# A change to a kernel

A Trainium2 kernel in raw Bass. Each change is traced through the code before it is run; then its result is given, and at the end why.

## The inputs

From the reference program:

~~~python
kernel_name = 'mk_lm_tower_d1_tok_ids1024_r4_de65ca'
~~~

The reference program's inputs, by name, type and shape:

~~~text
x: int32 [128, 128]
L0_tok_weight: float32 [32000, 256]
L0_attn_W_qkv: float32 [256, 768]
L0_attn_qn_w: float32 [256]
L0_attn_kn_w: float32 [256]
L0_attn_W_out: float32 [256, 256]
L0_attn_b_out: float32 [256]
L0_ffn_w_gate: int32 [768, 256]
L0_ffn_w_up: int32 [768, 256]
L0_ffn_w_down: int32 [256, 768]
~~~

## The kernel

This version passes the check below. Parts that the changes do not touch are left out, as marked.

~~~python
from contextlib import ExitStack
import concourse.bass as bass
from concourse import mybir
ALU = mybir.AluOpType
ACT = mybir.ActivationFunctionType
F32 = mybir.dt.float32
F16 = mybir.dt.float16
BF16 = mybir.dt.bfloat16
I32 = mybir.dt.int32
U32 = mybir.dt.uint32
AX_X = mybir.AxisListType.X
P = 128
TILES = 2
BLOCK = 32
HEAD = 16
W_SCALE = 32.0
# ... lines 17 to 20 left out
INT8 = 127.0
EPS_LN = 1e-5
EPS_RMS = 1e-6
EPS_DEN = 1e-6
class Group:
    def __init__(self, pair, offset):
        self.pair, self.offset = pair, offset
    def plus(self, n):
        return Group(self.pair, self.offset + n)
    @property
    def slot(self):
        return self.offset % 2
    @property
    def first(self):
        return isinstance(self.pair, int) and self.offset == 0
    def past(self, n):
        return not isinstance(self.pair, int) or self.offset >= n
    def count(self, per, done=0):
        return self.pair * (2 * per) + (self.offset * per + done)
    def slot_count(self, per, done=0):
        return self.pair * per + (self.offset // 2 * per + done)
def lm_tower(nc, tokens, table, w_qkv, qn_w, kn_w, norm_cols, w_out, b_out, w_gate, w_up, w_down, out):
    N, B = tokens.shape
    VOCAB, D = table.shape
    HID = w_gate.shape[1]
    NG = B // TILES
    C = D // P
    J = HID // P
    NB = TILES * D // BLOCK
    HC = P // HEAD
    TOK = TILES * P
    HB = 3
    KVW = P + HC
    assert J % HB == 0 and N == P and D == 256 and TILES == 2 and B % TILES == 0 and HID % P == 0
    ctx = ExitStack()
    with ctx:
        def sb(name, shape, dt):
            return ctx.enter_context(nc.sbuf_tensor(name, shape, dt))
# ... lines 59 to 67 left out
        wout_h = sb("wout_h", [P, C, D], F16)
        wout_l = sb("wout_l", [P, C, D], F16)
# ... lines 70 to 80 left out
        bias_row = sb("bias_row", [P, D], F32)
# ... lines 82 to 85 left out
        minus_half = sb("minus_half", [P, TILES], F32)
        plus_half = sb("plus_half", [P, TILES], F32)
        eps_ln = sb("eps_ln", [P, TILES], F32)
# ... lines 89 to 99 left out
        h0 = sb("h0", [P, 2, TILES * D], F32)
        stats1 = sb("stats1", [P, TILES, 6], F32)
        mv1 = sb("mv1", [P, TILES, 2], F32)
        var1 = sb("var1", [P, TILES], F32)
        rstd1 = sb("rstd1", [P, TILES], F32)
        xn = sb("xn", [P, TILES * D], F32)
        x_parts = sb("x_parts", [P, 2, C, TILES, P], F16)
        x_t = sb("x_t", [P, 2 * C * TILES, P], F16)
# ... lines 108 to 113 left out
        q_sq = sb("q_sq", [P, C, TOK], F32)
        q_sum = sb("q_sum", [P, TOK], F32)
        q_var = sb("q_var", [P, TILES], F32)
        q_eps = sb("q_eps", [P, TILES], F32)
        kv = sb("kv", [P, TILES, C, KVW], F32)
        den = sb("den", [P, TILES, C, HC], F32)
        rec = sb("rec", [P, TILES, C, HC], F32)
# ... lines 121 to 126 stand in the diff
        var2 = sb("var2", [P, TILES], F32)
# ... lines 128 to 134 stand in the diff
        hid_l = sb("hid_l", [P, J, TOK], F16)
        result = sb("result", [P, 2, TILES * D], F32)
        ps_k = [ps(f"ps_k{t}", [P, 2 * D]) for t in range(TILES)]
        ps_q = ps("ps_q", [P, 2 * D])
        ps_p = ps("ps_p", [P, 2 * D])
        ps_s = ps("ps_s", [P, 2 * D])
        ps_g = [ps(f"ps_g{b}", [P, 2, TOK]) for b in range(2)]
        ps_d = ps("ps_d", [P, TILES, D])
# ... lines 143 to 156 left out
        wout_low = sem("wout_low")
# ... lines 158 to 160 left out
        seen = sem("seen")
# ... lines 162 to 171 left out
        h0_done = sem("h0_done")
# ... lines 173 to 175 left out
        rstd1_done = sem("rstd1_done")
        bias_done = sem("bias_done")
        xn_done = sem("xn_done")
        xt_landed = sem("xt_landed")
        xh_done = sem("xh_done")
        xl_done = sem("xl_done")
        kvp_done = sem("kvp_done")
        q_done = sem("q_done")
# ... lines 184 to 189 left out
        qsq_done = sem("qsq_done")
        qsum_done = sem("qsum_done")
        qss_done = sem("qss_done")
        qvar_done = sem("qvar_done")
        qeps_done = sem("qeps_done")
# ... lines 195 to 197 left out
        den_done = sem("den_done")
        rec_done = sem("rec_done")
        on_done = sem("on_done")
        ot_landed = sem("ot_landed")
        oh_done = sem("oh_done")
        ol_done = sem("ol_done")
        proj_done = sem("proj_done")
        h1_done = sem("h1_done")
        stats2_done = sem("stats2_done")
        mv2_done = sem("mv2_done")
        var2_done = sem("var2_done")
        rstd2_done = sem("rstd2_done")
        yn_done = sem("yn_done")
        yt_landed = sem("yt_landed")
        yh_done = sem("yh_done")
        yl_done = sem("yl_done")
        gu_done = sem("gu_done")
        sg_done = sem("sg_done")
        hid_done = sem("hid_done")
        hh_done = sem("hh_done")
        hl_done = sem("hl_done")
        down_done = sem("down_done")
        res_done = sem("res_done")
        stored = [sem(f"stored_{s}") for s in range(2)]
        out_v = out.rearrange("(g t p) d -> g p t d", t=TILES, p=P)
        def parts(ap):
            v = ap.rearrange("p (n c t) e -> p n c (t e)", n=2, c=C)
            return v[:, 0], v[:, 1]
        def by_chunk(ap):
            return ap.rearrange("p (t c e) -> p c t e", t=TILES, c=C)
        def chunks(ap):
            return ap.rearrange("p (c e) -> p c e", c=C)
# ... lines 230 to 245 stand in the diff
            sp.dma_start(idx_all[:, :], tokens).then_inc(idx_landed, 16)
            sp.dma_start(norm_row[:, 0, :], qn_w.partition_broadcast(P)).then_inc(small_landed, 16)
            sp.dma_start(norm_row[:, 1, :], kn_w.partition_broadcast(P)).then_inc(small_landed, 16)
            sp.dma_start(norm_col[:, :, :], norm_cols).then_inc(small_landed, 16)
            sp.dma_start(bias_row[:, :], b_out.partition_broadcast(P)).then_inc(small_landed, 16)
            sp.dma_start(wqkv_f[:, :, :], w_qkv.rearrange("(c p) n -> p c n", p=P)).then_inc(wqkv_landed, 16)
            for t in range(TILES):
                sp.wait_ge(rows_landed[0][t], 16)
            sp.dma_start(wout_f[:, :, :], w_out.rearrange("(c p) n -> p c n", p=P)).then_inc(wout_landed, 16)
            sp.dma_start(gate_i[:, :, :], w_gate.rearrange("(c p) n -> p c n", p=P)).then_inc(ffn_landed, 16)
            sp.dma_start(up_i[:, :, :], w_up.rearrange("(c p) n -> p c n", p=P)).then_inc(ffn_landed, 16)
# ... lines 257 to 284 stand in the diff
        @block.gpsimd
        def _(pool):
            pool.memset(heads[:, :, :], 1.0).then_inc(set_pool, 1)
            pool.memset(ones_col[:, :], 1.0).then_inc(set_pool, 1)
            pool.memset(minus_half[:, :], -0.5).then_inc(set_pool, 1)
            pool.memset(plus_half[:, :], 0.5).then_inc(set_pool, 1)
            pool.memset(eps_ln[:, :], EPS_LN).then_inc(set_pool, 1)
            pool.memset(eps_k[:, :], EPS_RMS * W_SCALE ** 2).then_inc(set_pool, 1)
# ... lines 293 to 295 left out
            pool.wait_ge(set_pool, 7)
# ... lines 297 to 304 stand in the diff
                                       ALU.subtract).then_inc(hl_done, 1)
                def gather(t):
                    pool.indirect_dma_start(
# ... lines 308 to 317 stand in the diff
                    cols = m.count(TILES)
                    if isinstance(cols, int):
                        src = idx_all[:, cols:cols + TILES]
                    else:
                        src = idx_all[:, bass.ds(cols, TILES)]
                    for t in range(TILES):
# ... lines 324 to 336 stand in the diff
                    pool.wait_ge(var1_done, q.count(1, 1))
# ... lines 338 to 345 stand in the diff
                        pool.wait_ge(xs_done, m.count(1, -1))
                if attn:
                    pool.wait_ge(ssq_done, a.count(TILES, TILES))
                    pool.tensor_tensor(k_var[:, :], k_ssq[:, :], eps_k[:, :], ALU.add).then_inc(kvar_done, 1)
                    pool.wait_ge(kvar_done, a.count(1, 1))
                    if a.past(1):
                        pool.wait_ge(kvps_done, a.count(TILES))
# ... lines 353 to 365 stand in the diff
                        pool.wait_ge(pow2_done, n.count(1))
                        pool.wait_ge(shifted_done, n.count(1))
# ... lines 368 to 390 stand in the diff
            for c in range(C):
                act.wait_ge(wqkv_scaled, 2 * c + 2)
# ... lines 393 to 400 stand in the diff
                                   accum_out=k_ssq[:, t:t + 1]).then_inc(ssq_done, 1)
                def k_relu_tile(t):
                    if a.past(1):
                        act.wait_ge(kvps_done, a.count(TILES, t + 1 - TILES))
                    act.activation(k_relu[:, t, :], ps_k[t][:, 0:D], ACT.Relu).then_inc(kr_done, 1)
                def v_tile(t):
                    act.wait_ge(beta_done, a.count(1, 1))
# ... lines 408 to 416 stand in the diff
                    act.wait_ge(hid_done, fg.count(J, j + 1))
                    if fg.past(1):
                        act.wait_ge(down_done, fg.count(J, j + 1 - J))
# ... lines 420 to 438 stand in the diff
                        act.wait_ge(qsum_done, a.count(1))
                    act.activation(q_sq[:, :, :], ps_q[:, :].rearrange("p (c n) -> p c n", c=C),
                                   ACT.Square).then_inc(qsq_done, 1)
                    v_tile(0)
                    v_tile(1)
                    if a.past(1):
# ... lines 445 to 447 left out
                    if a.first:
                        act.wait_ge(ffn_landed, 48)
# ... lines 450 to 463 stand in the diff
                        act.wait_ge(proj_done, a.count(1))
                    for t in range(TILES):
# ... lines 466 to 481 stand in the diff
            done = [0]
# ... lines 483 to 487 left out
            chain(dve.tensor_scalar(sign_row[:, :, :], norm_row[:, :, :], 0.0, 2.0 * W_SCALE, ALU.is_ge, ALU.mult))
            chain(dve.tensor_scalar(sign_row[:, :, :], sign_row[:, :, :], -W_SCALE, None, ALU.add))
            chain(dve.tensor_tensor(norm_abs[:, :], norm_col[:, 0, :], norm_col[:, 1, :], ALU.mult))
            chain(dve.tensor_scalar(norm_neg[:, :], norm_abs[:, :], -1.0, None, ALU.mult))
# ... lines 492 to 498 left out
            def low_weights():
                for c in range(C):
                    dve.wait_ge(wqkv_high, c + 1)
                    dve.tensor_tensor(wqkv_l[:, c, :], wqkv_f[:, c, :], wqkv_h[:, c, :],
                                      ALU.subtract).then_inc(wqkv_low, 1)
                dve.wait_ge(wout_high, 1)
                dve.scalar_tensor_tensor(wout_l[:, :, :], wout_f[:, :, :], W_SCALE, wout_h[:, :, :],
                                         ALU.mult, ALU.subtract).then_inc(wout_low, 1)
            def masks():
                dve.wait_ge(set_pool, SET_POOL)
                for c in range(C):
                    dve.tensor_scalar(kv_mask[:, c, :], heads[:, :, :].rearrange("p h e -> p (h e)"),
# ... lines 511 to 518 stand in the diff
                        dve.wait_ge(hl_done, fg.count(J, j + 1 - HB))
                    dve.scalar_tensor_tensor(hid[:, j % HB, :], ps_g[j % 2][:, 1, :], 0.5 / INT8, sg[:, j % 2, :],
                                             ALU.mult, ALU.mult).then_inc(hid_done, 1)
                def kv_out(t):
                    if a.first and t == 0:
                        dve.wait_ge(masks_ready, 2 * C)
                    dve.wait_ge(kvps_done, a.count(TILES, t + 1))
                    if a.past(1):
                        dve.wait_ge(o_done, a.count(TILES, t + 1 - TILES))
                    src = ps_kv[t][:, 0:C * (P + 1)].rearrange("p (c e) -> p c e", c=C)
                    dve.tensor_tensor(kv[:, t, :, 0:P], src[:, :, 0:P], kv_mask[:, :, :], ALU.mult).then_inc(kv_done, 1)
                    dve.tensor_tensor(kv[:, t, :, P:KVW], src[:, :, P:P + 1].to_broadcast([P, C, HC]),
                                      sum_mask[:, :, :], ALU.mult).then_inc(kv_done, 1)
                def normaliser(t):
                    dve.wait_ge(o_done, a.count(TILES, t + 1))
                    src = ps_o[t][:, 0:C * KVW].rearrange("p (c e) -> p c e", c=C)
                    dve.tensor_scalar(den[:, t, :, :], src[:, :, P:KVW], q_eps[:, t:t + 1], None,
                                      ALU.add).then_inc(den_done, 1)
                def inverse(t):
                    dve.wait_ge(den_done, a.count(TILES, t + 1))
                    dve.reciprocal(rec[:, t, :, :], den[:, t, :, :]).then_inc(rec_done, 1)
                def normalise(t):
                    if a.past(1):
                        dve.wait_ge(ol_done, a.count(TILES, t + 1 - TILES))
                    dve.wait_ge(rec_done, a.count(TILES, t + 1))
                    src = ps_o[t][:, 0:C * KVW].rearrange("p (c e) -> p c e", c=C)
                    dve.tensor_tensor(on[:, t, :].rearrange("p (c h e) -> p c h e", c=C, h=HC),
                                      src[:, :, 0:P].rearrange("p c (h e) -> p c h e", h=HC),
                                      rec[:, t, :, :].unsqueeze(3).to_broadcast([P, C, HC, HEAD]),
                                      ALU.mult).then_inc(on_done, 1)
                def attention_low(t):
# ... lines 550 to 571 stand in the diff
                        dve.bn_stats(stats1[:, t, :], h0[:, q.slot, t * D:(t + 1) * D]).then_inc(stats1_done, 1)
                    dve.wait_ge(stats1_done, q.count(TILES, TILES))
                    dve.sem_inc(seen, 1)
                    for t in range(TILES):
# ... lines 576 to 620 stand in the diff
                        dve.wait_ge(xs_done, n.count(1))
                    dve.reciprocal(inv_scale[:, :], scale[:, :]).then_inc(inv_done, 1)
# ... lines 623 to 650 stand in the diff
                                      ALU.bitwise_and).then_inc(pow2_done, 1)
                    dve.wait_ge(pow2_done, n.count(1, 1))
                    if n.past(1):
                        dve.wait_ge(grid_done, n.count(1))
                    dve.tensor_scalar(magic[:, :], pow2[:, :], MIN_POW, TO_ULP, ALU.max, ALU.mult).then_inc(magic_done, 1)
# ... lines 656 to 678 stand in the diff
            pe.wait_ge(set_pool, SET_POOL)
            def high_products(dst, x, w_h, w_l):
                for c in range(C):
                    pe.matmul(dst, *order(x, w_h, c), start=(c == 0), stop=False)
                    pe.matmul(dst, *order(x, w_l, c), start=False, stop=False)
            def low_products(dst, x, w_h):
                for c in range(C):
                    last = pe.matmul(dst, *order(x, w_h, c), start=False, stop=(c == C - 1))
# ... lines 687 to 694 stand in the diff
                            pe.wait_ge(kv_done, a.count(2 * TILES))
                    else:
                        if a.past(1):
                            pe.wait_ge(on_done, a.count(TILES))
                    xt = [lambda c, s=s: s[:, c, t * P:(t + 1) * P] for s in parts(x_t[:, :, :])]
                    w = [lambda c, s=s: s[:, c, D:3 * D] for s in (wqkv_h, wqkv_l)]
                    if t == 0:
                        if a.first:
                            pe.wait_ge(wqkv_low, C)
                        pe.wait_ge(xt_landed, a.count(16, 16))
                    high_products(ps_k[t][:, :], xt[0], w[0], w[1])
                    low_products(ps_k[t][:, :], xt[1], w[0]).then_inc(kvp_done, 1)
                def down(fg, j):
                    pe.wait_ge(hl_done, fg.count(J, j + 1))
                    if j == 0:
                        if fg.past(1):
                            pe.wait_ge(res_done, fg.count(1))
                    for t in range(TILES):
                        for n, part in enumerate((hid_h, hid_l)):
                            last = pe.matmul(ps_d[:, t, :], part[:, j, t * P:(t + 1) * P], down_w[:, j, :],
                                             start=(j == 0 and t == 0 and n == 0),
# ... lines 716 to 728 stand in the diff
                                                 start=(n == 0 and m == 0 and c == 0),
                                                 stop=(n == 1 and m == 1 and c == C - 1), skip_group_check=True)
                    last.then_inc(gu_done, 1)
                def kv_product(t):
                    pe.wait_ge(v_done, a.count(TILES, t + 1))
                    for c in range(C):
                        last = pe.matmul(ps_kv[t][:, c * (P + 1):(c + 1) * (P + 1)],
                                         k_relu[:, t, c * P:(c + 1) * P], v_aug[:, t, c, :], start=True, stop=True)
                    last.then_inc(kvps_done, 1)
                def attend(t):
# ... lines 739 to 741 left out
                    for c in range(C):
                        last = pe.matmul(ps_o[t][:, c * KVW:(c + 1) * KVW], q_relu[:, c, t * P:(t + 1) * P],
                                         kv[:, t, c, :], start=True, stop=True)
                    last.then_inc(o_done, 1)
# ... lines 746 to 751 stand in the diff
                        w = [lambda c, s=s: s[:, c, m * P:(m + 1) * P] for s in (wqkv_h, wqkv_l)]
                        xt = [lambda c, s=s: s[:, c, :] for s in parts(x_t[:, :, :])]
                        high_products(ps_q[:, m * TOK:(m + 1) * TOK], xt[0], w[0], w[1])
# ... lines 755 to 762 stand in the diff
                    kv_product(0)
                    kv_product(1)
                if attn:
                    if a.past(1):
                        pe.wait_ge(h1_done, a.count(1))
                    pe.wait_ge(qsum_done, a.count(1, 1))
                    for t in range(TILES):
                        last = pe.matmul(ps_p[:, t:t + 1], q_sum[:, t * P:(t + 1) * P], ones_col[:, :],
                                         start=True, stop=True)
                    last.then_inc(qss_done, 1)
                    attend(0)
# ... lines 774 to 806 stand in the diff
# ... lines 807 to 835 left out
~~~

## The check

Each version is built for the chip and then run in the instruction-level simulator with its race detector on. The run must end, and the outputs must be finite and agree with the reference within bounds. A version can fail by a data race, a semaphore race, a deadlock, NaN or inf, wrong values, a read of memory that it has not written, or a refusal by the build. The simulator fills memory that was never written with NaN and refuses most reads of bytes that still belong to an earlier tile.

## Change 1, to the kernel above

~~~diff
--- before.py
+++ after.py
@@ -121,6 +121,7 @@
         on = sb("on", [P, TILES, D], F32)
         o_parts = sb("o_parts", [P, 2, C, TILES, P], F16)
         o_t = sb("o_t", [P, 2 * C * TILES, P], F16)
+        h0_bias = sb("h0_bias", [P, TILES * D], F32)
         h1 = sb("h1", [P, 2, TILES * D], F32)
         stats2 = sb("stats2", [P, TILES, 6], F32)
         mv2 = sb("mv2", [P, TILES, 2], F32)
@@ -128,7 +129,7 @@
         rstd2 = sb("rstd2", [P, TILES], F32)
         yn = sb("yn", [P, TILES * D], F32)
         y_parts = sb("y_parts", [P, 2, C, TILES, P], F16)
-        y_t = sb("y_t", [P, 2 * C * TILES, P], F16)
+        y_t = sb("y_t", [P, 2, 2 * C * TILES, P], F16)
         sg = sb("sg", [P, 2, TOK], F32)
         hid = sb("hid", [P, HB, TOK], F32)
         hid_h = sb("hid_h", [P, J, TOK], F16)
@@ -230,16 +231,16 @@
         blocks = lambda ap: ap.rearrange("p (b e) -> p b e", e=BLOCK)
         def spread(ap):
             return ap.unsqueeze(2).to_broadcast([P, NB, BLOCK])
-        FIRST_LOOP, LAST_LOOP = 3, NG - 5
+        FIRST_LOOP, LAST_LOOP = 4, NG - 5
         PAIRS = (LAST_LOOP - FIRST_LOOP + 1) // 2
         def run(eng, step):
             for g in range(-4, FIRST_LOOP):
-                step(Group(0, g), True, g + 3 >= 0, g + 2 >= 0, g + 1 >= 0, g >= 0, g >= 1)
+                step(Group(0, g), True, g >= -3, g >= -2, g >= -1, g >= 0, g >= 1, g >= 2)
             with eng.Fori(0, PAIRS) as pair:
                 for o in range(2):
-                    step(Group(pair, FIRST_LOOP + o), True, True, True, True, True, True)
-            for g in range(FIRST_LOOP + 2 * PAIRS, NG + 1):
-                step(Group(0, g), g + 4 < NG, g + 3 < NG, g + 2 < NG, g + 1 < NG, g < NG, True)
+                    step(Group(pair, FIRST_LOOP + o), True, True, True, True, True, True, True)
+            for g in range(FIRST_LOOP + 2 * PAIRS, NG + 2):
+                step(Group(0, g), g + 4 < NG, g + 3 < NG, g + 2 < NG, g + 1 < NG, g < NG, g - 1 < NG, True)
         block = ctx.enter_context(nc.Block())
         @block.sync
         def _(sp):
@@ -257,28 +258,28 @@
             sp.dma_start(down_i[:, :, :], w_down.rearrange("(j p) n -> p j n", p=P)).then_inc(ffn_landed, 16)
             def transpose(dst, src, landed):
                 sp.sem_inc(transposing, 1)
-                sp.dma_start_transpose(dst[:, :, :], src[:, :, :, :, :].rearrange("p n c t e -> p (n c t e)")
+                sp.dma_start_transpose(dst, src[:, :, :, :, :].rearrange("p n c t e -> p (n c t e)")
                                        ).then_inc(landed, 16)
-            def step(g, load, quant, norm, attn, ffn, tail):
-                q, a, f, b = g.plus(2), g.plus(1), g, g.plus(-1)
-                if ffn:
-                    sp.wait_ge(yl_done, f.count(TILES, TILES))
-                    transpose(y_t, y_parts, yt_landed)
+            def step(g, load, quant, norm, attn, proj, ffn, tail):
+                q, a, f, c = g.plus(2), g.plus(1), g, g.plus(-2)
                 if norm:
                     sp.wait_ge(xl_done, q.count(1, 1))
-                    transpose(x_t, x_parts, xt_landed)
-                if attn:
-                    sp.wait_ge(ol_done, a.count(TILES, TILES))
-                    transpose(o_t, o_parts, ot_landed)
+                    transpose(x_t[:, :, :], x_parts, xt_landed)
                 if tail:
-                    sp.wait_ge(res_done, b.count(1, 1))
-                    row = b.count(1)
-                    src = result[:, b.slot, :].rearrange("p (t d) -> p t d", t=TILES)
+                    sp.wait_ge(res_done, c.count(1, 1))
+                    row = c.count(1)
+                    src = result[:, c.slot, :].rearrange("p (t d) -> p t d", t=TILES)
                     if isinstance(row, int):
                         dst = out_v[row]
                     else:
                         dst = out_v[bass.ds(row, 1)].rearrange("g p t d -> (g p) t d")
-                    sp.dma_start(dst, src).then_inc(stored[b.slot], 16)
+                    sp.dma_start(dst, src).then_inc(stored[c.slot], 16)
+                if attn:
+                    sp.wait_ge(ol_done, a.count(TILES, TILES))
+                    transpose(o_t[:, :, :], o_parts, ot_landed)
+                if proj:
+                    sp.wait_ge(yl_done, f.count(TILES, TILES))
+                    transpose(y_t[:, f.slot], y_parts, yt_landed)
             run(sp, step)
             for s in range(2):
                 sp.wait_ge(stored[s], 16 * (NG // 2))
@@ -297,8 +298,8 @@
             pool.affine_select(out=heads[:, :, :], in_=heads[:, :, :], compare_op=ALU.is_ge, fill=0.0,
                                base=HEAD - 1, pattern=[[HEAD, HC], [0, HEAD]], channel_multiplier=-1).then_inc(set_pool, 1)
             pool.wait_ge(idx_landed, 16)
-            def step(g, load, quant, norm, attn, ffn, tail):
-                m, n, q, a, f, b = g.plus(4), g.plus(3), g.plus(2), g.plus(1), g, g.plus(-1)
+            def step(g, load, quant, norm, attn, proj, ffn, tail):
+                m, n, q, a, f, b, c = (g.plus(i) for i in (4, 3, 2, 1, 0, -1, -2))
                 def low_part(fg, j):
                     pool.wait_ge(hh_done, fg.count(J, j + 1))
                     pool.tensor_tensor(hid_l[:, j, :], hid[:, j % HB, :], hid_h[:, j, :],
@@ -308,10 +309,12 @@
                         raw[:, m.slot, t * D:(t + 1) * D], None, table,
                         bass.IndirectOffsetOnAxis(ap=idx_now[:, m.slot, t:t + 1].bitcast(U32), axis=0),
                     ).then_inc(rows_landed[m.slot][t], 16)
+                if tail:
+                    low_part(c, 4)
                 if norm:
                     pool.wait_ge(grid_done, q.count(1, 1))
                     if q.past(2):
-                        pool.wait_ge(h1_done, q.count(1, -1))
+                        pool.wait_ge(bias_done, q.count(1, -1))
                     pool.tensor_tensor(blocks(h0[:, q.slot, :]), blocks(grid[:, :]), spread(scale[:, :]),
                                        ALU.mult).then_inc(h0_done, 1)
                 if load:
@@ -324,13 +327,8 @@
                         if m.past(2):
                             pool.wait_ge(rows_landed[m.slot][t], m.slot_count(16))
                     pool.tensor_copy(idx_now[:, m.slot, :], src).then_inc(idx_staged, 1)
-                if ffn:
-                    pool.wait_ge(mv2_done, f.count(TILES, TILES))
-                    pool.tensor_tensor(var2[:, :], mv2[:, :, 1], eps_ln[:, :], ALU.add).then_inc(var2_done, 1)
-                    pool.wait_ge(var2_done, f.count(1, 1))
-                    if f.past(1):
-                        pool.wait_ge(yn_done, f.count(TILES))
-                    pool.tensor_tensor(rstd2[:, :], var2[:, :], minus_half[:, :], ALU.pow).then_inc(rstd2_done, 1)
+                if tail:
+                    low_part(c, 5)
                 if norm:
                     pool.wait_ge(mv1_done, q.count(TILES, TILES))
                     pool.tensor_tensor(var1[:, :], mv1[:, :, 1], eps_ln[:, :], ALU.add).then_inc(var1_done, 1)
@@ -338,8 +336,6 @@
                     if q.past(1):
                         pool.wait_ge(xn_done, q.count(TILES))
                     pool.tensor_tensor(rstd1[:, :], var1[:, :], minus_half[:, :], ALU.pow).then_inc(rstd1_done, 1)
-                if tail:
-                    low_part(b, 5)
                 if load:
                     pool.wait_ge(idx_staged, m.count(1, 1))
                     if m.past(2):
@@ -353,13 +349,6 @@
                     pool.tensor_tensor(v_aug[:, :, :, P], k_var[:, :].unsqueeze(2).to_broadcast([P, TILES, C]),
                                        minus_half[:, 0:1].unsqueeze(2).to_broadcast([P, TILES, C]),
                                        ALU.pow).then_inc(beta_done, 1)
-                if load:
-                    gather(0)
-                if attn:
-                    pool.wait_ge(qvar_done, a.count(1, 1))
-                    if a.past(1):
-                        pool.wait_ge(den_done, a.count(TILES))
-                    pool.tensor_tensor(q_eps[:, :], q_var[:, :], plus_half[:, :], ALU.pow).then_inc(qeps_done, 1)
                 if quant:
                     pool.wait_ge(inv_done, n.count(1, 1))
                     if n.past(1):
@@ -368,23 +357,35 @@
                     pool.tensor_tensor(blocks(xs[:, :]), blocks(raw[:, n.slot, :]), spread(inv_scale[:, :]),
                                        ALU.mult).then_inc(xs_done, 1)
                 if load:
-                    gather(1)
-                if ffn:
-                    low_part(f, 0)
-                    low_part(f, 1)
+                    gather(0)
                 if quant:
                     pool.wait_ge(magic_done, n.count(1, 1))
                     pool.tensor_tensor(shifted[:, :], xs[:, :], magic[:, :], ALU.add).then_inc(shifted_done, 1)
+                if attn:
+                    pool.wait_ge(qvar_done, a.count(1, 1))
+                    if a.past(1):
+                        pool.wait_ge(den_done, a.count(TILES))
+                    pool.tensor_tensor(q_eps[:, :], q_var[:, :], plus_half[:, :], ALU.pow).then_inc(qeps_done, 1)
+                if load:
+                    gather(1)
+                if proj:
+                    pool.wait_ge(mv2_done, f.count(TILES, TILES))
+                    pool.tensor_tensor(var2[:, :], mv2[:, :, 1], eps_ln[:, :], ALU.add).then_inc(var2_done, 1)
+                    pool.wait_ge(var2_done, f.count(1, 1))
+                    if f.past(1):
+                        pool.wait_ge(yn_done, f.count(TILES))
+                    pool.tensor_tensor(rstd2[:, :], var2[:, :], minus_half[:, :], ALU.pow).then_inc(rstd2_done, 1)
                 if ffn:
-                    low_part(f, 2)
-                    low_part(f, 3)
+                    low_part(b, 0)
                 if quant:
                     pool.wait_ge(shifted_done, n.count(1, 1))
                     if n.past(1):
                         pool.wait_ge(h0_done, n.count(1))
                     pool.tensor_tensor(grid[:, :], shifted[:, :], magic[:, :], ALU.subtract).then_inc(grid_done, 1)
                 if ffn:
-                    low_part(f, 4)
+                    low_part(b, 1)
+                    low_part(b, 2)
+                    low_part(b, 3)
             run(pool, step)
         @block.scalar
         def _(act):
@@ -393,8 +394,8 @@
                 act.activation(wqkv_h[:, c, :], wqkv_f[:, c, :], ACT.Copy).then_inc(wqkv_high, 1)
             act.wait_ge(wout_landed, 16)
             act.activation(wout_h[:, :, :], wout_f[:, :, :], ACT.Copy, scale=W_SCALE).then_inc(wout_high, 1)
-            def step(g, load, quant, norm, attn, ffn, tail):
-                q, a, f, b = g.plus(2), g.plus(1), g, g.plus(-1)
+            def step(g, load, quant, norm, attn, proj, ffn, tail):
+                q, a, f, b, c = (g.plus(i) for i in (2, 1, 0, -1, -2))
                 def k_square(t):
                     act.wait_ge(kvp_done, a.count(TILES, t + 1))
                     act.activation(sq_junk[:, t, :], ps_k[t][:, 0:D], ACT.Square, scale=D ** -0.5,
@@ -408,9 +409,9 @@
                     act.activation(v_aug[:, t, :, 0:P], ps_k[t][:, D:2 * D].rearrange("p (c e) -> p c e", c=C),
                                    ACT.Copy, scale=v_aug[:, t, 0, P:P + 1]).then_inc(v_done, 1)
                 def hidden(j):
-                    act.wait_ge(gu_done, f.count(J, j + 1))
-                    if f.past(1) or j >= 2:
-                        act.wait_ge(hid_done, f.count(J, j + 1 - 2))
+                    act.wait_ge(gu_done, b.count(J, j + 1))
+                    if b.past(1) or j >= 2:
+                        act.wait_ge(hid_done, b.count(J, j + 1 - 2))
                     act.activation(sg[:, j % 2, :], ps_g[j % 2][:, 0, :], ACT.Silu,
                                    scale=1.0 / INT8).then_inc(sg_done, 1)
                 def high_part(fg, j):
@@ -420,19 +421,18 @@
                     act.activation(hid_h[:, j, :], hid[:, j % HB, :], ACT.Copy).then_inc(hh_done, 1)
                 if attn:
                     k_square(0)
+                    k_relu_tile(0)
                 if tail:
-                    high_part(b, 5)
-                if attn:
-                    k_relu_tile(0)
+                    high_part(c, 5)
+                if attn:
                     k_square(1)
                     k_relu_tile(1)
-                if ffn:
-                    if f.past(1):
-                        act.wait_ge(yt_landed, f.count(16))
-                        act.wait_ge(gu_done, f.count(J))
-                    for t in range(TILES):
-                        act.wait_ge(yn_done, f.count(TILES, t + 1))
-                        act.activation(y_parts[:, 0, :, t, :], chunks(yn[:, t * D:(t + 1) * D]), ACT.Copy).then_inc(yh_done, 1)
+                if norm:
+                    act.wait_ge(xn_done, q.count(TILES, TILES))
+                    if q.past(1):
+                        act.wait_ge(xt_landed, q.count(16))
+                        act.wait_ge(q_done, q.count(1))
+                    act.activation(x_parts[:, 0], by_chunk(xn[:, :]), ACT.Copy).then_inc(xh_done, 1)
                 if attn:
                     act.wait_ge(q_done, a.count(1, 1))
                     if a.past(1):
@@ -450,14 +450,6 @@
                         act.activation(gate_w[:, :, :], gate_i[:, :, :], ACT.Copy).then_inc(ffn_w_ready, 1)
                         act.activation(up_w[:, :, :], up_i[:, :, :], ACT.Copy).then_inc(ffn_w_ready, 1)
                         act.activation(down_w[:, :, :], down_i[:, :, :], ACT.Copy).then_inc(ffn_w_ready, 1)
-                if norm:
-                    act.wait_ge(xn_done, q.count(TILES, TILES))
-                    if q.past(1):
-                        act.wait_ge(xt_landed, q.count(16))
-                        act.wait_ge(q_done, q.count(1))
-                    act.activation(x_parts[:, 0], by_chunk(xn[:, :]), ACT.Copy).then_inc(xh_done, 1)
-                if ffn:
-                    hidden(0)
                 if attn:
                     if a.past(1):
                         act.wait_ge(ot_landed, a.count(16))
@@ -466,16 +458,26 @@
                         act.wait_ge(on_done, a.count(TILES, t + 1))
                         act.activation(o_parts[:, 0, :, t, :], chunks(on[:, t, :]), ACT.Copy).then_inc(oh_done, 1)
                 if ffn:
-                    high_part(f, 0)
+                    hidden(0)
                     hidden(1)
-                    high_part(f, 1)
+                    high_part(b, 0)
+                if proj:
+                    if f.past(1):
+                        act.wait_ge(yt_landed, f.count(16))
+                    if f.past(2):
+                        act.wait_ge(gu_done, f.count(J, -J))
+                    for t in range(TILES):
+                        act.wait_ge(yn_done, f.count(TILES, t + 1))
+                        act.activation(y_parts[:, 0, :, t, :], chunks(yn[:, t * D:(t + 1) * D]), ACT.Copy).then_inc(yh_done, 1)
+                if ffn:
+                    high_part(b, 1)
                     hidden(2)
+                    high_part(b, 2)
                     hidden(3)
-                    high_part(f, 2)
+                    high_part(b, 3)
                     hidden(4)
-                    high_part(f, 3)
+                    high_part(b, 4)
                     hidden(5)
-                    high_part(f, 4)
             run(act, step)
         @block.vector
         def _(dve):
@@ -511,8 +513,8 @@
                                       norm_abs[:, c:c + 1], None, ALU.mult).then_inc(masks_ready, 1)
                     dve.tensor_scalar(sum_mask[:, c, :], heads[:, :, 0], norm_abs[:, c:c + 1], None,
                                       ALU.mult).then_inc(masks_ready, 1)
-            def step(g, load, quant, norm, attn, ffn, tail):
-                n, q, a, f, b = g.plus(3), g.plus(2), g.plus(1), g, g.plus(-1)
+            def step(g, load, quant, norm, attn, proj, ffn, tail):
+                n, q, a, f, b, c = (g.plus(i) for i in (3, 2, 1, 0, -1, -2))
                 def hidden(fg, j):
                     dve.wait_ge(sg_done, fg.count(J, j + 1))
                     if fg.past(1) or j >= HB:
@@ -550,22 +552,8 @@
                     dve.wait_ge(oh_done, a.count(TILES, t + 1))
                     dve.tensor_tensor(o_parts[:, 1, :, t, :], chunks(on[:, t, :]), o_parts[:, 0, :, t, :],
                                       ALU.subtract).then_inc(ol_done, 1)
-                if ffn:
-                    dve.wait_ge(proj_done, f.count(1, 1))
-                    dve.wait_ge(bias_done, f.count(1, 1))
-                    dve.scalar_tensor_tensor(h1[:, f.slot, :], ps_p[:, :], W_SCALE ** -2, h0[:, f.slot, :],
-                                             ALU.mult, ALU.add).then_inc(h1_done, 1)
-                    dve.wait_ge(h1_done, f.count(1, 1))
-                    for t in range(TILES):
-                        dve.bn_stats(stats2[:, t, :], h1[:, f.slot, t * D:(t + 1) * D]).then_inc(stats2_done, 1)
-                    if f.past(1):
-                        dve.wait_ge(var2_done, f.count(1))
-                    dve.wait_ge(stats2_done, f.count(TILES, TILES))
-                    dve.sem_inc(seen, 1)
-                    for t in range(TILES):
-                        dve.bn_aggr(mv2[:, t, :], stats2[:, t, :]).then_inc(mv2_done, 1)
                 if tail:
-                    hidden(b, 5)
+                    hidden(c, 5)
                 if norm:
                     dve.wait_ge(h0_done, q.count(1, 1))
                     for t in range(TILES):
@@ -576,45 +564,26 @@
                         dve.bn_aggr(mv1[:, t, :], stats1[:, t, :]).then_inc(mv1_done, 1)
                     if q.first:
                         masks()
-                if ffn:
-                    dve.wait_ge(rstd2_done, f.count(1, 1))
-                    if f.past(1):
-                        dve.wait_ge(yl_done, f.count(TILES))
-                    for t in range(TILES):
-                        dve.tensor_scalar(yn[:, t * D:(t + 1) * D], h1[:, f.slot, t * D:(t + 1) * D],
-                                          mv2[:, t, 0:1], rstd2[:, t:t + 1], ALU.subtract,
-                                          ALU.mult).then_inc(yn_done, 1)
-                    for t in range(TILES):
-                        dve.wait_ge(yh_done, f.count(TILES, t + 1))
-                        dve.tensor_tensor(y_parts[:, 1, :, t, :], chunks(yn[:, t * D:(t + 1) * D]),
-                                          y_parts[:, 0, :, t, :], ALU.subtract).then_inc(yl_done, 1)
-                if norm:
-                    dve.wait_ge(rstd1_done, q.count(1, 1))
-                    if q.past(1):
-                        dve.wait_ge(xh_done, q.count(1))
-                        dve.wait_ge(xl_done, q.count(1))
-                    for t in range(TILES):
-                        dve.tensor_scalar(xn[:, t * D:(t + 1) * D], h0[:, q.slot, t * D:(t + 1) * D],
-                                          mv1[:, t, 0:1], rstd1[:, t:t + 1], ALU.subtract,
-                                          ALU.mult).then_inc(xn_done, 1)
                 if quant:
                     for t in range(TILES):
                         dve.wait_ge(rows_landed[n.slot][t], n.slot_count(16, 16))
                     dve.tensor_reduce(amax[:, :], blocks(raw[:, n.slot, :]), AX_X, ALU.max,
                                       apply_absolute_value=True).then_inc(amax_done, 1)
-                if attn:
-                    dve.wait_ge(qsq_done, a.count(1, 1))
-                    if a.past(1):
-                        dve.wait_ge(qss_done, a.count(1))
-                    dve.tensor_tensor(q_sum[:, :], q_sq[:, 0, :], q_sq[:, 1, :], ALU.add).then_inc(qsum_done, 1)
                 if quant:
                     dve.wait_ge(amax_done, n.count(1, 1))
                     if n.past(1):
                         dve.wait_ge(h0_done, n.count(1))
                     dve.tensor_scalar(scale[:, :], amax[:, :], 1.0 / MAX_VAL, 2.0 ** -126, ALU.mult,
                                       ALU.max).then_inc(scale_done, 1)
-                if attn:
-                    kv_out(0)
+                if norm:
+                    dve.wait_ge(rstd1_done, q.count(1, 1))
+                    if q.past(1):
+                        dve.wait_ge(xh_done, q.count(1))
+                        dve.wait_ge(xl_done, q.count(1))
+                    for t in range(TILES):
+                        dve.tensor_scalar(xn[:, t * D:(t + 1) * D], h0[:, q.slot, t * D:(t + 1) * D],
+                                          mv1[:, t, 0:1], rstd1[:, t:t + 1], ALU.subtract,
+                                          ALU.mult).then_inc(xn_done, 1)
                 if quant:
                     dve.wait_ge(scale_done, n.count(1, 1))
                     if n.past(1):
@@ -623,28 +592,19 @@
                     if n.first:
                         scale_wqkv(0)
                 if attn:
-                    kv_out(1)
-                if attn:
-                    dve.wait_ge(qss_done, a.count(1, 1))
-                    dve.tensor_scalar(q_var[:, :], ps_p[:, 0:TILES], EPS_DEN ** 2 / D,
-                                      EPS_DEN ** 2 * EPS_RMS * W_SCALE ** 2, ALU.mult, ALU.add).then_inc(qvar_done, 1)
-                    dve.wait_ge(qeps_done, a.count(1, 1))
-                    normaliser(0)
-                    inverse(0)
-                    normaliser(1)
-                    normalise(0)
-                    inverse(1)
-                    normalise(1)
-                    attention_low(0)
-                if ffn:
-                    hidden(f, 0)
-                if attn:
-                    attention_low(1)
+                    dve.wait_ge(qsq_done, a.count(1, 1))
+                    if a.past(1):
+                        dve.wait_ge(qss_done, a.count(1))
+                    dve.tensor_tensor(q_sum[:, :], q_sq[:, 0, :], q_sq[:, 1, :], ALU.add).then_inc(qsum_done, 1)
                 if norm:
                     dve.wait_ge(xh_done, q.count(1, 1))
                     dve.tensor_tensor(x_parts[:, 1], by_chunk(xn[:, :]), x_parts[:, 0], ALU.subtract).then_inc(xl_done, 1)
-                if ffn:
-                    hidden(f, 1)
+                if tail:
+                    dve.wait_ge(down_done, c.count(J, J))
+                    if c.past(2):
+                        dve.wait_ge(stored[c.slot], c.slot_count(16))
+                    dve.scalar_tensor_tensor(result[:, c.slot, :], ps_d[:, :, :].rearrange("p t d -> p (t d)"),
+                                             2.0 / INT8, h1[:, c.slot, :], ALU.mult, ALU.add).then_inc(res_done, 1)
                 if quant:
                     dve.wait_ge(xs_done, n.count(1, 1))
                     dve.tensor_scalar(pow2[:, :].bitcast(I32), xs[:, :].bitcast(I32), EXPONENT, None,
@@ -656,23 +616,70 @@
                     if n.first:
                         scale_wqkv(1)
                         low_weights()
+                if proj:
+                    dve.wait_ge(proj_done, f.count(1, 1))
+                    dve.wait_ge(bias_done, f.count(1, 1))
+                    if f.past(2):
+                        dve.wait_ge(res_done, f.count(1, -1))
+                    dve.scalar_tensor_tensor(h1[:, f.slot, :], ps_p[:, :], W_SCALE ** -2, h0_bias[:, :],
+                                             ALU.mult, ALU.add).then_inc(h1_done, 1)
+                if attn:
+                    kv_out(0)
+                    kv_out(1)
+                if attn:
+                    dve.wait_ge(qss_done, a.count(1, 1))
+                    dve.tensor_scalar(q_var[:, :], ps_p[:, 0:TILES], EPS_DEN ** 2 / D,
+                                      EPS_DEN ** 2 * EPS_RMS * W_SCALE ** 2, ALU.mult, ALU.add).then_inc(qvar_done, 1)
+                if attn:
+                    dve.wait_ge(h0_done, a.count(1, 1))
+                    if a.past(1):
+                        dve.wait_ge(h1_done, a.count(1))
+                    dve.tensor_tensor(h0_bias[:, :].rearrange("p (t d) -> p t d", t=TILES),
+                                      h0[:, a.slot, :].rearrange("p (t d) -> p t d", t=TILES),
+                                      bias_row[:, :].unsqueeze(1).to_broadcast([P, TILES, D]),
+                                      ALU.add).then_inc(bias_done, 1)
+                if proj:
+                    dve.wait_ge(h1_done, f.count(1, 1))
+                    for t in range(TILES):
+                        dve.bn_stats(stats2[:, t, :], h1[:, f.slot, t * D:(t + 1) * D]).then_inc(stats2_done, 1)
+                    if f.past(1):
+                        dve.wait_ge(var2_done, f.count(1))
+                    dve.wait_ge(stats2_done, f.count(TILES, TILES))
+                    dve.sem_inc(seen, 1)
+                    for t in range(TILES):
+                        dve.bn_aggr(mv2[:, t, :], stats2[:, t, :]).then_inc(mv2_done, 1)
+                if attn:
+                    dve.wait_ge(qeps_done, a.count(1, 1))
+                    normaliser(0)
+                    inverse(0)
+                    normaliser(1)
+                    normalise(0)
+                    inverse(1)
+                    normalise(1)
                 if ffn:
-                    hidden(f, 2)
-                if tail:
-                    dve.wait_ge(down_done, b.count(J, J))
-                    if b.past(2):
-                        dve.wait_ge(stored[b.slot], b.slot_count(16))
-                    dve.scalar_tensor_tensor(result[:, b.slot, :], ps_d[:, :, :].rearrange("p t d -> p (t d)"),
-                                             2.0 / INT8, h1[:, b.slot, :], ALU.mult, ALU.add).then_inc(res_done, 1)
+                    hidden(b, 0)
+                if attn:
+                    attention_low(0)
+                    attention_low(1)
+                if proj:
+                    dve.wait_ge(rstd2_done, f.count(1, 1))
+                    if f.past(1):
+                        dve.wait_ge(yl_done, f.count(TILES))
+                    for t in range(TILES):
+                        dve.tensor_scalar(yn[:, t * D:(t + 1) * D], h1[:, f.slot, t * D:(t + 1) * D],
+                                          mv2[:, t, 0:1], rstd2[:, t:t + 1], ALU.subtract,
+                                          ALU.mult).then_inc(yn_done, 1)
                 if ffn:
-                    hidden(f, 3)
-                if attn:
-                    dve.wait_ge(xn_done, a.count(TILES, TILES))
-                    rows = h0[:, a.slot, :].rearrange("p (t d) -> p t d", t=TILES)
-                    dve.tensor_tensor(rows, rows, bias_row[:, :].unsqueeze(1).to_broadcast([P, TILES, D]),
-                                      ALU.add).then_inc(bias_done, 1)
+                    hidden(b, 1)
+                if proj:
+                    for t in range(TILES):
+                        dve.wait_ge(yh_done, f.count(TILES, t + 1))
+                        dve.tensor_tensor(y_parts[:, 1, :, t, :], chunks(yn[:, t * D:(t + 1) * D]),
+                                          y_parts[:, 0, :, t, :], ALU.subtract).then_inc(yl_done, 1)
                 if ffn:
-                    hidden(f, 4)
+                    hidden(b, 2)
+                    hidden(b, 3)
+                    hidden(b, 4)
             run(dve, step)
         @block.tensor
         def _(pe):
@@ -687,8 +694,8 @@
                 return last
             def order(x, w, c):
                 return (w(c), x(c)) if x(c).shape[1] == TOK else (x(c), w(c))
-            def step(g, load, quant, norm, attn, ffn, tail):
-                a, f, b = g.plus(1), g, g.plus(-1)
+            def step(g, load, quant, norm, attn, proj, ffn, tail):
+                a, f, b, e = g.plus(1), g, g.plus(-1), g.plus(-2)
                 def project_kv(t):
                     if t == 0:
                         if a.past(1):
@@ -716,13 +723,13 @@
                                              stop=(j == J - 1 and t == TILES - 1 and n == 1), skip_group_check=True)
                     last.then_inc(down_done, 1)
                 def gate_up(j):
-                    if f.past(1) or j >= 2:
-                        pe.wait_ge(hid_done, f.count(J, j + 1 - 2))
-                    if f.first and j == 0:
+                    if b.past(1) or j >= 2:
+                        pe.wait_ge(hid_done, b.count(J, j + 1 - 2))
+                    if b.first and j == 0:
                         pe.wait_ge(ffn_w_ready, 3)
                     if j == 0:
-                        pe.wait_ge(yt_landed, f.count(16, 16))
-                    for n, part in enumerate(parts(y_t[:, :, :])):
+                        pe.wait_ge(yt_landed, b.count(16, 16))
+                    for n, part in enumerate(parts(y_t[:, b.slot])):
                         for m, w in enumerate((gate_w, up_w)):
                             for c in range(C):
                                 last = pe.matmul(ps_g[j % 2][:, m, :], w[:, c, j * P:(j + 1) * P], part[:, c, :],
@@ -746,6 +753,9 @@
                 if attn:
                     project_kv(0)
                     project_kv(1)
+                if tail:
+                    down(e, 4)
+                if attn:
                     if a.past(1):
                         pe.wait_ge(qr_done, a.count(1))
                     for m in range(C):
@@ -755,8 +765,18 @@
                         last = low_products(ps_q[:, m * TOK:(m + 1) * TOK], xt[1], w[0])
                     last.then_inc(q_done, 1)
                 if tail:
-                    down(b, 1)
-                    down(b, 2)
+                    down(e, 5)
+                if proj:
+                    pe.wait_ge(qvar_done, f.count(1, 1))
+                    pe.wait_ge(ot_landed, f.count(16, 16))
+                    if f.first:
+                        pe.wait_ge(wout_low, 1)
+                    w = [lambda c, s=s: s[:, c, :] for s in (wout_h, wout_l)]
+                    for t in range(TILES):
+                        ot = [lambda c, s=s: s[:, c, t * P:(t + 1) * P] for s in parts(o_t[:, :, :])]
+                        high_products(ps_p[:, t * D:(t + 1) * D], ot[0], w[0], w[1])
+                        last = low_products(ps_p[:, t * D:(t + 1) * D], ot[1], w[0])
+                    last.then_inc(proj_done, 1)
                 if attn:
                     if a.past(1):
                         pe.wait_ge(on_done, a.count(TILES, 1 - TILES))
@@ -774,33 +794,15 @@
                     attend(1)
                 if ffn:
                     gate_up(0)
-                if tail:
+                    gate_up(1)
+                    gate_up(2)
+                    down(b, 0)
+                    gate_up(3)
+                    down(b, 1)
+                    gate_up(4)
+                    down(b, 2)
+                    gate_up(5)
                     down(b, 3)
-                if ffn:
-                    gate_up(1)
-                if tail:
-                    down(b, 4)
-                if ffn:
-                    gate_up(2)
-                if tail:
-                    down(b, 5)
-                if ffn:
-                    gate_up(3)
-                    down(f, 0)
-                    gate_up(4)
-                if attn:
-                    pe.wait_ge(qvar_done, a.count(1, 1))
-                    pe.wait_ge(ot_landed, a.count(16, 16))
-                    if a.first:
-                        pe.wait_ge(wout_low, 1)
-                    w = [lambda c, s=s: s[:, c, :] for s in (wout_h, wout_l)]
-                    for t in range(TILES):
-                        ot = [lambda c, s=s: s[:, c, t * P:(t + 1) * P] for s in parts(o_t[:, :, :])]
-                        high_products(ps_p[:, t * D:(t + 1) * D], ot[0], w[0], w[1])
-                        last = low_products(ps_p[:, t * D:(t + 1) * D], ot[1], w[0])
-                    last.then_inc(proj_done, 1)
-                if ffn:
-                    gate_up(5)
             run(pe, step)
 def kernel(**inputs):
     import numpy as np
~~~

### Trace

1. Hunks in order.
- SBUF: adds `h0_bias` (512 fp32, 2048 B per partition); gives `y_t` two slots (+2048 B).
- `run`: FIRST_LOOP 4, a new `proj` stage at g, `ffn` at g-1, `tail` at g-2, epilogue to NG+1.
- sync: order x, store, o, y; y goes into `y_t[:, f.slot]`.
- gpsimd: `low_part` on b (0..3) and c (4, 5); h0 waits `bias_done`; rstd2 moves.
- scalar: `hidden`/`high_part` on b and c; x_parts earlier; y_parts waits `gu_done` with -J.
- vector: h1 reads `h0_bias`; bias separate; result earlier; many moves.
- tensor: `down(e,4)`, `down(e,5)`, proj(f) before the kv products, then gates of b with downs 0..3.

2. Stage bookkeeping. The prologue runs g=-4..3: attn starts at -1 (a=0), proj at 0 (f=0), ffn at 1 (b=0), tail at 2 (c=0). The first loop trip has g=4, c=2, so `past(2)`, which is always true in the loop, is true in fact. `c.slot_count(16)` = pair*16 + 16: one earlier store in slot 0, correct. With NG=16 (an example), PAIRS=4 covers 4..11; the epilogue runs 12..17; `g + 4 < NG` is false at 12, and group 15 was loaded at g=11. Last ffn is at g=NG, last tail at NG+1. J is 6 by the indices used, and parts 0..3 then 4, 5 cover it once.

3. `h0` reuse. Pool writes `h0[:, q.slot, :]` after `bias_done >= q-1`, that is after bias of group q-2. Other readers of that slot are bn_stats and xn of q-2. Is their completion known? DVE waited `stats1_done`, and `xh_done` for that group one step before bias; ACT took xn_done before xh. So bias follows both by semaphores. Bias of f ran in step g-1, so there is no circular wait.

4. `h0_bias`, one buffer. Bias(a) waits `h1_done, a.count(1)`: h1 of f has completed. h1(f) waits `bias_done, f.count(1, 1)`, satisfied in the preceding step. At a=0, bias at g=-1 writes before h1(0) at g=0. No unwritten read.

5. `h1` slots. h1(f) overwrites f-2, whose last reader is result(c), c=f-2. The line `dve.wait_ge(res_done, f.count(1, -1))` needs f-1 results. At g=2 that is 1, and tail c=0 sits earlier in the same DVE step. yn(f-2) is covered by the `yh_done` waits, stats2 by `stats2_done`.

6. PSUM bank `ps_p`. proj(f) writes after `qvar_done, f.count(1, 1)`, so the q_var(f) read is over. The q sum matmul for a waits `h1_done, a.count(1)`, so h1(f) has read. q_var(a) waits qss_done. PE writes and DVE reads of the bank never overlap, the care that the Trainium skill's PSUM page asks for per bank and quadrant.

7. `y_t` and `y_parts`. y_parts(f) waits `yt_landed` 16f (transpose f-1 landed) and, from f=2, `gu_done` (f-1)*6, gates of groups up to f-2. The transpose of f waits yl_done, behind yh_done. So slot f%2 is free. PE reads `y_t[:, b.slot]` after 16(b+1). Could two transposes share `yt_landed` in flight, which the DMA page warns of? Transpose f follows the wait for 16f, so only one is in flight. All transposes are issued from SP, one stream. The slice keeps [P, 8, P], so `parts` still fits.

8. `o_t`, `o_parts`: ACT waits `ot_landed` 16a and `proj_done` a, both for f, before o_parts(a); proj(f) on PE is in the same step, before kv_product(a), and needs only ot_landed(f) and qvar(f) from step g-1. x_parts(q) waits `q_done` a+1, PE's third item; PE reaches it after `down(e,4)`, which needs Pool's first item, whose hh_done 5 came at the end of ACT's previous step.

9. Deadlock, first half of a middle step. DVE hidden(c,5) needs sg 6 from the previous step; ACT high_part(c,5) needs it and k tile 0; Pool low_part(c,5) needs that; rstd1 follows; DVE xn; inv; Pool xs (after beta, whose ssq comes from ACT's k_square(1)). ACT x_parts takes xn and q_done(a); q_sq; v tiles take beta. DVE q_sum takes qsq; x low takes xh; result takes down 6 on PE, which needs Pool's hl 6. pow2/magic take xs. h1(f) takes proj_done(f). No item depends on a later one.

10. Second half. kv_out needs kvps, from v_done. PE's qss needs h1(f) and q_sum, both earlier on DVE. q_var, bias, stats2 follow; Pool serves shifted, q_eps, then rstd2 in DVE's order. normalise needs o_done from attend, which follows qss. ACT o_parts takes on_done, then hidden(0), hidden(1); gate_up(0), (1) need hid counts 6b-1 and 6b, the latter from hidden(c,5). DVE hidden(b,0) gives high_part(b,0). ACT y_parts waits yn(f), and DVE reaches yn after attention_low, with rstd2 from Pool before `low_part(b, 0)`. Does DVE hidden(b,1) need anything behind y_parts? It needs sg 2, issued before. No cycle.

11. Hidden tail. gate_up(3) needs hid 2; down(b,0) needs hl 1 and `res_done` b (group c's result, earlier). hidden(b,3) on DVE needs hl 1, hidden(4) hl 2; Pool gives those after high parts 0, 1. gate_up(5) needs hid 4 after down(b,2) with hl 3: high_part(b,2) precedes hidden(3) on ACT, so hl 3 arrives. ACT hidden(5) ends the step.

12. Buffers crossing steps. `hid[2]`: hidden(c,5), then hidden(b,2) waits hl 6b, every low part of c. `hid_h` row 4 of b waits down_done of c's row 4 (count 5), done by `down(e, 4)` in the same step. `ps_d`: down(b,0) starts only after result(c). `sg` and `ps_g` keep their two-back waits with b substituted throughout.

13. Moved Pool work. grid(n) waits h0_done of q, done early; xs waits pow2 and shifted of n-1. `var2` reuse: `var2_done` guards mv2, and `yn_done` guards rstd2. The k buffers on ACT keep the kvps waits. The PSUM aliases of `ps_kv`/`ps_o` and their definition are left out; the relative order project, q, kv, attend and its waits is unchanged, and proj touches only `ps_p`.

14. First trips. g=-3: low_weights waits wout_high, fed by SP after group 0's gathers at g=-4, on which Pool has no other block. g=-1: ffn weights are cast on ACT; `b.first` at g=1 waits `ffn_w_ready` 3. `wout_low` is waited at `f.first`, g=0, ahead of use.

15. Space and operands. Growth is 4 KiB against a printed set of small tensors; the total is not formable. h1 has one PSUM tensor input and one SBUF input; bias has two SBUF inputs starting at partition 0. All legal.

16. Weighing. No fault has been followed through. The riskiest new access is the overwrite of h1's slot after two groups, closed by `dve.wait_ge(res_done, f.count(1, -1))`; next is `y_t`, closed by `act.wait_ge(gu_done, f.count(J, -J))`. The forecast is that the version passes.

Verdict before the run: it passes the check (chance of passing: 90 in 100).

### Result

The version passed the check.

## Why change 1 passed

A near version deadlocked:

~~~text
DeadlockException: Deadlock detected!
simulate(): machine quiescent with 47 timeline(s) still parked — deadlock:
  core 0 I-1865: parked on SemWait { wait: SyncWait { sync_type: semaphore, id: 169, ant_name: Some("yh_done"), wait_mode: sem_ge_imm, wait_value: Some(3), wait_reg: None }, receive_overhead_ns: 7 }
  core 0 I-2917: parked on SemWait { wait: SyncWait { sync_type: semaphore, id: 175, ant_name: Some("hl_done"), wait_mode: sem_ge_imm, wait_value: Some(2), wait_reg: None }, receive_overhead_ns: 29 }
[cut]
~~~

From that version to this one:

~~~diff
--- before.py
+++ after.py
@@ -130,5 +130,5 @@
         yn = sb("yn", [P, TILES * D], F32)
         y_parts = sb("y_parts", [P, 2, C, TILES, P], F16)
-        y_t = sb("y_t", [P, 2 * C * TILES, P], F16)
+        y_t = sb("y_t", [P, 2, 2 * C * TILES, P], F16)
         sg = sb("sg", [P, 2, TOK], F32)
         hid = sb("hid", [P, HB, TOK], F32)
@@ -259,5 +259,5 @@
             def transpose(dst, src, landed):
                 sp.sem_inc(transposing, 1)
-                sp.dma_start_transpose(dst[:, :, :], src[:, :, :, :, :].rearrange("p n c t e -> p (n c t e)")
+                sp.dma_start_transpose(dst, src[:, :, :, :, :].rearrange("p n c t e -> p (n c t e)")
                                        ).then_inc(landed, 16)
             def step(g, load, quant, norm, attn, proj, ffn, tail):
@@ -265,5 +265,5 @@
                 if norm:
                     sp.wait_ge(xl_done, q.count(1, 1))
-                    transpose(x_t, x_parts, xt_landed)
+                    transpose(x_t[:, :, :], x_parts, xt_landed)
                 if tail:
                     sp.wait_ge(res_done, c.count(1, 1))
@@ -277,8 +277,8 @@
                 if attn:
                     sp.wait_ge(ol_done, a.count(TILES, TILES))
-                    transpose(o_t, o_parts, ot_landed)
+                    transpose(o_t[:, :, :], o_parts, ot_landed)
                 if proj:
                     sp.wait_ge(yl_done, f.count(TILES, TILES))
-                    transpose(y_t, y_parts, yt_landed)
+                    transpose(y_t[:, f.slot], y_parts, yt_landed)
             run(sp, step)
             for s in range(2):
@@ -465,5 +465,6 @@
                     if f.past(1):
                         act.wait_ge(yt_landed, f.count(16))
-                        act.wait_ge(gu_done, f.count(J))
+                    if f.past(2):
+                        act.wait_ge(gu_done, f.count(J, -J))
                     for t in range(TILES):
                         act.wait_ge(yn_done, f.count(TILES, t + 1))
@@ -729,5 +730,5 @@
                     if j == 0:
                         pe.wait_ge(yt_landed, b.count(16, 16))
-                    for n, part in enumerate(parts(y_t[:, :, :])):
+                    for n, part in enumerate(parts(y_t[:, b.slot])):
                         for m, w in enumerate((gate_w, up_w)):
                             for c in range(C):
~~~

The most fragile place is ACT's `y_parts` copy, which sits between `high_part(b, 0)` and `high_part(b, 1)`. The near version waited there for `gu_done, f.count(J)`. At f=1 that is 6, every gate of b=0, yet those gates run in the same step, and gates 4 and 5 need ACT work queued behind the wait.

By the code, gates 0 to 2 need at most one hidden product and `down(b, 0)` takes hl 1. `gate_up(3)` takes hid 2, because DVE computes `hidden(b, 1)` before its yh wait. `down(b, 1)` then needs hl 2, hence `high_part(b, 1)`, so `gu_done` stops at 4.

The message agrees. `yh_done` 3 is `f.count(TILES, 1)` at f=1, likely DVE's low `y_parts` line. `hl_done` 2 is likely PE's `down(b, 1)`. ACT's own wait is not in the printed part.

The passing version waits `if f.past(2)` for `f.count(J, -J)`, 6(f-1), gates up to f-2, all issued by PE by the end of the previous step, where ACT had already served them. This leaves gates of f-1 possibly still reading `y_t`, so the second slot, `y_t[:, f.slot]` against `y_t[:, b.slot]`, makes the weaker wait safe. The deciding rule comes from the code: an in-order queue must not wait for work that needs its own later instructions.

On a chip. No chip run of this version is shown, and a pass in the simulator leaves that open.

The trace in hindsight. The forecast was right. Steps 7 and 11 decided it. Step 7 read the `gu_done` wait as (f-1)*6, gates up to f-2, and matched it to the slots of `y_t`; step 11 followed hl and hid through the gates. What is missing is the liveness side: step 7 treats that wait only as protection of the buffer, and step 10 never says that the waited gates belong to the previous step, whereas a wait for 6f would have closed a cycle. The pass settles the SBUF total that step 15 could not form and, for the simulator, the PSUM aliases that step 13 left to unprinted definitions.

To carry over. When a stage is moved one step later in a software pipeline, recount each buffer-reuse wait that sits before that stage's own work on the same queue: if its target now falls in the current step, it can wait for instructions behind itself, and loosening it needs another buffer slot or the same wait at a later place that is still before the overwrite.
